# A change to a kernel

A Trainium2 kernel in Tile for eight cores. Each change is traced through the code before it is run; then its result is given, and at the end why.

## The inputs

From the reference program:

~~~python
kernel_name = 'mk_sandwich_d2_jaxref_r8_72d48a'
~~~

The reference program's inputs, by name, type and shape, before any split over the cores:

~~~text
L0_attn_x: bfloat16 [8, 512, 128]
L0_attn_ln1_w: bfloat16 [6, 128]
L0_attn_ln1_b: bfloat16 [6, 128]
L0_attn_wq: bfloat16 [6, 128, 128]
L0_attn_wk: bfloat16 [6, 128, 128]
L0_attn_wv: bfloat16 [6, 128, 128]
L0_attn_wo: bfloat16 [6, 128, 128]
L0_attn_bo: bfloat16 [6, 128]
L0_attn_ln2_w: bfloat16 [6, 128]
L0_attn_ln2_b: bfloat16 [6, 128]
L0_attn_w1: bfloat16 [6, 128, 512]
L0_attn_w2: bfloat16 [6, 512, 128]
L0_ffn_W_fc: bfloat16 [512, 128]
L0_ffn_W_proj: bfloat16 [128, 512]
L1_attn_Win: bfloat16 [128, 128]
L1_attn_bin_: bfloat16 [128]
L1_attn_A_log: bfloat16 [128, 64]
L1_attn_B: bfloat16 [128, 64]
L1_attn_C: bfloat16 [128, 64]
L1_attn_Dp: bfloat16 [128]
L1_attn_dt: bfloat16 [128]
L1_attn_Wout: bfloat16 [128, 128]
L1_attn_bout: bfloat16 [128]
L1_ffn_W_r: bfloat16 [128, 128]
L1_ffn_W_k: bfloat16 [128, 128]
L1_ffn_W_v: bfloat16 [128, 128]
L1_ffn_mu_r: bfloat16 [128]
L1_ffn_mu_k: bfloat16 [128]
~~~

## The kernel

This version passes the check below.

~~~python
import math
import numpy as np
import ml_dtypes
import concourse.bass as bass
import concourse.tile as tile
from concourse import mybir
F = mybir.ActivationFunctionType
A = mybir.AluOpType
AX = mybir.AxisListType
BF = mybir.dt.bfloat16
F32 = mybir.dt.float32
F32R = mybir.dt.float32r
DEPTH = 6
NLIM, QLIM = 1.0, 0.1
GROUP = [list(range(8))]
SH = ("core_a", "core_b", "hbm")
def input_shard_spec():
    return {
        "L0_attn_x": (SH, None, None),
        "L1_attn_A_log": (SH, None),
        "L1_attn_B": (SH, None),
        "L1_attn_C": (SH, None),
        "L1_attn_Dp": (SH,),
        "L1_attn_dt": (SH,),
    }
def _spike_thresholds():
    def count(y):
        m, c = 0.0, 0
        for _ in range(5):
            m = 0.9 * m + y - (1.0 if m > 1.0 else 0.0)
            c += m > 1.0
        return c
    th = []
    for k in range(1, 6):
        lo, hi = 0.0, 4.0
        for _ in range(80):
            mid = 0.5 * (lo + hi)
            lo, hi = (lo, mid) if count(mid) >= k else (mid, hi)
        th.append(hi)
    return th
def _consts():
    bf = ml_dtypes.bfloat16
    eye = np.eye(128, dtype=np.float32)
    cen = eye - 1.0 / 128
    blk = np.kron(np.eye(8), np.ones((16, 16))).astype(np.float32)
    small = np.concatenate([eye, cen, blk, 0.5 * cen, np.kron(np.eye(8), np.ones((16, 1)))], axis=1).astype(bf)
    p = np.arange(128)
    f = np.arange(512)
    l = 4 * p[:, None] + np.arange(4)[None, :]
    th = 2 * np.pi * (f + 0.25) / 512
    ang = l[:, :, None] * th[None, None, :]
    fwd = np.stack([np.cos(ang), np.sin(ang)], axis=1).reshape(128, 2 * 4 * 512).astype(bf)
    fp = (np.arange(4)[None, :] * 128 + p[:, None])
    lc = 4 * (np.arange(512) % 128) + np.arange(512) // 128
    ang2 = (2 * np.pi * (fp + 0.25) / 512)[:, :, None] * lc[None, None, :]
    inv = (np.stack([np.cos(ang2), np.sin(ang2)], axis=1) / 512).reshape(128, 2 * 4 * 512).astype(bf)
    return small, fwd, inv
def kernel(tc, ins, outs):
    nc = tc.nc
    small_np, fwd_np, inv_np = _consts()
    small_d = nc.inline_tensor(small_np, name="c_small")
    fwd_d = nc.inline_tensor(fwd_np, name="c_fwd")
    inv_d = nc.inline_tensor(inv_np, name="c_inv")
    TH = _spike_thresholds()
    H2 = range(2)
    with (
        tc.sbuf_pool(name="cst", bufs=1) as cst,
        tc.sbuf_pool(name="wrk", bufs=2) as wrk,
        tc.psum_pool(name="ps", bufs=1) as ps,
        nc.allow_low_precision(reason="bf16 branches"),
        nc.allow_non_contiguous_dma("weights"),
    ):
        V, S, G, T = nc.vector, nc.scalar, nc.gpsimd, nc.tensor
        def mm(out, lhsT, rhs, start=True, stop=True, **k):
            return T.matmul(out, lhsT, rhs, start=start, stop=stop, skip_group_check=True, **k)
        def bank(name, dt=F32, w=512):
            return ps.tile([128, w], dt, name=name, tag="w", bufs=5)
        def bgbank(name, dt=F32, w=512):
            return ps.tile([128, w], dt, name=name, tag="bg", bufs=1)
        def flat(ap):
            return ap.rearrange("p a b -> p (a b)")
        S.preload_act_table_set("natural_log_exp_and_others")
        def D(out, in_):
            nc.sync.dma_start(out=out, in_=in_)
        x0 = cst.tile([128, 4, 128], BF, name="x0")
        D(x0[:], ins["L0_attn_x"][0].rearrange("(p t) c -> p t c", t=4))
        small = cst.tile([128, 520], BF, name="small")
        D(small[:], small_d[:, :])
        I, C, BLK, CH, HB = small[:, 0:128], small[:, 128:256], small[:, 256:384], small[:, 384:512], small[:, 512:520]
        rowsA = cst.tile([12, 128], BF, name="rowsA")
        rowsB = cst.tile([22, 128], BF, name="rowsB")
        wqkv = cst.tile([128, 6, 3, 128], BF, name="wqkv")
        wo2 = cst.tile([128, 6, 5, 128], BF, name="wo2")
        w1 = cst.tile([128, 6, 512], BF, name="w1")
        L = lambda n: ins["L0_attn_" + n]
        D(rowsA[0:6, :], L("ln1_w")[:, :])
        for j, n in enumerate(("wq", "wk", "wv")):
            D(wqkv[:, 0, j, :], L(n)[0])
        D(rowsA[6:12, :], L("ln1_b")[:, :])
        D(rowsB[0:6, :], L("ln2_w")[:, :])
        D(rowsB[6:12, :], L("ln2_b")[:, :])
        D(rowsB[12:18, :], L("bo")[:, :])
        D(wo2[:, 0, 0, :], L("wo")[0])
        D(w1[:, 0, :], L("w1")[0])
        D(wo2[:, 0, 1:5, :], L("w2")[0].rearrange("(b f) c -> f b c", b=4))
        for k, n in enumerate(("L1_attn_bout", "L1_ffn_mu_r", "L1_ffn_mu_k", "L1_attn_bin_")):
            D(rowsB[18 + k:19 + k, :], ins[n][:].unsqueeze(0))
        for j, n in enumerate(("wq", "wk", "wv")):
            D(wqkv[:, 1:6, j, :], L(n)[1:6].rearrange("i p c -> p i c"))
        D(wo2[:, 1:6, 0, :], L("wo")[1:6].rearrange("i p c -> p i c"))
        D(w1[:, 1:6, :], L("w1")[1:6].rearrange("i p c -> p i c"))
        for i in range(1, DEPTH):
            D(wo2[:, i, 1:5, :], L("w2")[i].rearrange("(b f) c -> f b c", b=4))
        binr = cst.tile([1, 128], BF, name="binr")
        D(binr[:], ins["L1_attn_bin_"][:].unsqueeze(0))
        dpr = cst.tile([1, 16], BF, name="dpr")
        D(dpr[:], ins["L1_attn_Dp"][:].unsqueeze(0))
        ssm = cst.tile([8, 3, 2, 64], BF, name="ssm")
        for k, n in enumerate(("A_log", "B", "C")):
            D(ssm[:, k], ins["L1_attn_" + n].rearrange("(h d) n -> d h n", h=2))
        dtt = cst.tile([8, 2], BF, name="dtt")
        D(dtt[:], ins["L1_attn_dt"][:].rearrange("(h d) -> d h", h=2))
        fcw = cst.tile([128, 4, 128], BF, name="fcw")
        D(fcw[:], ins["L0_ffn_W_fc"].rearrange("(b f) c -> f b c", b=4))
        pjw = cst.tile([128, 512], BF, name="pjw")
        D(pjw[:], ins["L0_ffn_W_proj"][:, :])
        sq5 = cst.tile([128, 5, 128], BF, name="sq5")
        for k, n in enumerate(("L1_attn_Win", "L1_attn_Wout", "L1_ffn_W_r", "L1_ffn_W_k", "L1_ffn_W_v")):
            D(sq5[:, k], ins[n][:, :])
        fwd = cst.tile([128, 2, 4, 512], BF, name="fwd")
        D(fwd[:].rearrange("p a b c -> p (a b c)"), fwd_d[:, :])
        inv = cst.tile([128, 2, 4, 512], BF, name="inv")
        D(inv[:].rearrange("p a b c -> p (a b c)"), inv_d[:, :])
        def const(name, v, dt=F32, w=1):
            t = cst.tile([128, w], dt, name=name)
            V.memset(t[:], v)
            return t
        eps = const("eps", 1e-5)
        eps25 = const("eps25", 25e-5)
        eps4 = const("eps4", 4e-5)
        oc = const("oc", 1.0 / 128, BF)
        o1 = const("o1", 1.0, BF, 128)
        nth = cst.tile([128, 5], F32, name="nth")
        for k in range(5):
            V.memset(nth[:, k:k + 1], -float(TH[k]))
        bs = cst.tile([128, 4, 6], F32, name="bs")
        mv = cst.tile([128, 4, 2], F32, name="mv")
        lv0 = cst.tile([128, 4], F32, name="lv0")
        rs0 = cst.tile([128, 4], F32, name="rs0")
        h0 = cst.tile([128, 4, 128], F32R, name="h0")
        for h in H2:
            sl = slice(2 * h, 2 * h + 2)
            for t in (2 * h, 2 * h + 1):
                V.bn_stats(bs[:, t, :], x0[:, t, :])
            for t in (2 * h, 2 * h + 1):
                V.bn_aggr(mv[:, t, :], bs[:, t, :])
            S.activation(lv0[:, sl], mv[:, sl, 1], F.Ln, bias=eps[:, 0:1])
            S.activation(rs0[:, sl], lv0[:, sl], F.Exp, scale=-0.5)
        Ir = cst.tile([128, 128], F32R, name="Ir")
        V.tensor_copy(Ir[:], I)
        for t in range(4):
            V.tensor_scalar(h0[:, t, :], x0[:, t, :], mv[:, t, 0:1], rs0[:, t:t + 1], op0=A.subtract, op1=A.mult)
        Z = [ps.tile([128, 512], F32, name=f"Z{h}", tag="Z", bufs=2) for h in H2]
        def enter():
            for h in H2:
                for t in range(2):
                    mm(Z[h][:, t * 128:t * 128 + 128], h0[:, 2 * h + t, :], Ir[:], start=t == 0)
        enter()
        ZA = [z[:, 0:256] for z in Z]
        def columns(rows, n, name):
            p = bgbank(name + "_p", BF, 1024)
            T.transpose(p[:, 0:n], rows[:], I[0:n, 0:n])
            v = cst.tile([128, n], F32, name=name)
            V.tensor_copy(v[:], p[:, 0:n])
            b = cst.tile([128, n], BF, name=name + "b")
            V.tensor_copy(b[:], p[:, 0:n])
            return v, b
        vA, vAb = columns(rowsA, 12, "vA")
        def ln(h, src, cb=None, out=None, fine=False, e=eps):
            cp = wrk.tile([128, 256], F32 if fine else BF, name="cp", tag=f"cp{h}{fine}")
            sq = wrk.tile([128, 256], BF, name="sq", tag=f"sq{h}")
            def copy():
                if cb is None:
                    V.tensor_copy(cp[:], src)
                else:
                    V.tensor_scalar(cp[:], src, cb, None, op0=A.add)
            if True:
                S.activation(sq[:], src, F.Square, bias=0.0 if cb is None else cb)
                copy()
            else:
                copy()
                V.tensor_tensor(sq[:], cp[:], cp[:], op=A.mult)
            r = bank("lnr")
            for t in range(2):
                mm(r[:, 256 + t:257 + t], sq[:, t * 128:t * 128 + 128], oc[:])
            spare = bank("spare")
            for _ in range(6):
                mm(spare[:, 0:128], I, sq[:, 0:128])
            lv = wrk.tile([128, 2], F32, name="lv", tag=f"lv{h}")
            S.activation(lv[:], r[:, 256:258], F.Ln, bias=e[:, 0:1])
            rs = wrk.tile([128, 2], F32R if fine else BF, name="rs", tag=f"rs{h}{fine}")
            S.activation(rs[:], lv[:], F.Exp, scale=-0.5)
            for t in range(2):
                mm(r[:, t * 128:t * 128 + 128], rs[:, t:t + 1].to_broadcast([128, 128]), Ir[:] if fine else I)
            if out is None:
                out = wrk.tile([128, 256], F32R if fine else BF, name="xn", tag=f"xn{h}{fine}")[:]
            a, b = cp[:], r[:, 0:256]
            if len(out.shape) == 3:
                a, b = (v.rearrange("p (a b) -> p a b", a=2) for v in (a, b))
            V.tensor_tensor(out, a, b, op=A.mult)
            return out
        If = cst.tile([128, 128], F32, name="If")
        G.tensor_copy(If[:], I)
        bqs = cst.tile([128, 6, 4], F32, name="bqs")
        def prep_a(i):
            wf = cst.tile([128, 3, 128], BF, name=f"wf{i}")
            E = V if i == 0 else G
            E.tensor_scalar(flat(wf[:]), flat(wqkv[:, i]), vA[:, i:i + 1], 1.0, op0=A.mult, op1=A.mult)
            pb = bgbank("pq")
            mm(pb[:, 0:1], wqkv[:, i, 0, :], vAb[:, 6 + i:7 + i])
            mm(pb[:, 1:2], wqkv[:, i, 2, :], vAb[:, 6 + i:7 + i])
            sqw = wrk.tile([128, 256], BF, name="sqw")
            G.tensor_tensor(sqw[:], flat(wf[:])[:, 0:256], flat(wf[:])[:, 0:256], op=A.mult)
            bq = bqs[:, i, :]
            V.tensor_copy(bq[:, 0:2], pb[:, 0:2])
            return dict(wf=wf, bq=bq, sqw=sqw)
        def prep_b(i, d, cb):
            E = V if i == 0 else G
            l2w, l2b, bo = vBs[0][:, i:i + 1], vBs[1][:, 6 + i:7 + i], vBs[1][:, 12 + i:13 + i]
            woc = cst.tile([128, 5, 128], BF, name=f"woc{i}")
            smm = wrk.tile([128, 5], F32, name="smm")
            if i == 0:
                sm = wrk.tile([128, 5], F32, name="sm")
                V.tensor_reduce(sm[:], wo2[:, i], axis=AX.X, op=A.add)
                V.tensor_scalar(smm[:], sm[:], 1.0 / 128, None, op0=A.mult)
                V.tensor_tensor(woc[:], wo2[:, i], smm[:].unsqueeze(2).to_broadcast([128, 5, 128]), op=A.subtract)
            else:
                tr = wrk.tile([128, 5, 128], F32, name="tr")
                src, k, at = wo2[:, i], 64, 0
                while k >= 1:
                    dst = tr[:, :, at:at + k]
                    G.tensor_tensor(dst, src[:, :, 0:k], src[:, :, k:2 * k], op=A.add)
                    src, at, k = dst, at + k, k // 2
                G.tensor_scalar(smm[:].unsqueeze(2), src, 1.0 / 128, 1.0, op0=A.mult, op1=A.mult)
                G.tensor_tensor(woc[:], wo2[:, i], smm[:].unsqueeze(2).to_broadcast([128, 5, 128]), op=A.subtract)
            w1f = cst.tile([128, 512], BF, name=f"w1f{i}")
            E.tensor_scalar(w1f[:], w1[:, i], l2w, 0.99, op0=A.mult, op1=A.mult)
            pb = bgbank("pb")
            for k in range(2):
                mm(pb[:, 10 + k:11 + k], d["sqw"][:, k * 128:k * 128 + 128], o1[:, 0:1])
            V.tensor_copy(d["bq"][:, 2:4], pb[:, 10:12])
            for b in range(4):
                mm(pb[:, b:b + 1], w1[:, i, b * 128:b * 128 + 128], l2b)
            b1 = cst.tile([128, 4], F32, name=f"b1{i}")
            V.tensor_scalar(b1[:], pb[:, 0:4], 0.99, None, op0=A.mult)
            bb = wrk.tile([128, 5], BF, name="bb")
            V.tensor_copy(bb[:, 0:4], pb[:, 0:4])
            V.tensor_copy(bb[:, 4:5], d["bq"][:, 1:2])
            mm(pb[:, 8:9], woc[:, 0, :], bb[:, 4:5], stop=False)
            mm(pb[:, 8:9], C, bo, start=False)
            for b in range(4):
                mm(pb[:, 9:10], woc[:, 1 + b, :], bb[:, b:b + 1], start=b == 0, stop=b == 3)
            cbs = cst.tile([128, 2], F32, name=f"cbs{i}")
            if cb is None:
                V.tensor_copy(cbs[:, 0:1], pb[:, 8:9])
            else:
                V.tensor_tensor(cbs[:, 0:1], pb[:, 8:9], cb, op=A.add)
            V.scalar_tensor_tensor(cbs[:, 1:2], pb[:, 9:10], 0.01, cbs[:, 0:1], op0=A.mult, op1=A.add)
            pt = bgbank("pt", BF, 1024)
            for b in range(4):
                T.transpose(pt[:, b * 128:b * 128 + 128], w1[:, i, b * 128:b * 128 + 128], I)
            w1t = wrk.tile([128, 512], BF, name="w1t")
            S.activation(w1t[:], pt[:, 0:512], F.Copy)
            pl = bgbank("pl")
            for b in range(4):
                mm(pl[:, 0:128], w1t[:, b * 128:b * 128 + 128], woc[:, 1 + b, :], start=b == 0, stop=b == 3)
            lin = cst.tile([128, 128], BF, name=f"lin{i}")
            V.tensor_scalar(lin[:], pl[:, 0:128], l2w, 0.01, op0=A.mult, op1=A.mult)
            d.update(w1f=w1f, woc=woc, b1=b1, lin=lin, ca=cbs[:, 0:1], cf=cbs[:, 1:2])
        P = [prep_a(0)]
        vs = [cst.tile([128, 2, 128], BF, name=f"vs{h}") for h in H2]
        vBs = []
        def layer(i, safe=False, between=None):
            d = P[i]
            wf = d["wf"]
            cb = P[i - 1]["cf"] if i else None
            kq, vp, ek, eq = [], [], [], []
            xs = [ln(h, ZA[h], cb) for h in H2]
            if safe:
                km = wrk.tile([128, 3], F32, name="km")
                for h in H2:
                    kT = bank("kT")
                    mm(kT[:, 0:256], wf[:, 1, :], xs[h])
                    V.tensor_reduce(km[:, h:h + 1], kT[:, 0:256], axis=AX.X, op=A.max, negate=True)
                V.tensor_tensor(km[:, 2:3], km[:, 0:1], km[:, 1:2], op=A.min)
                dk = wrk.tile([128, 128], BF, name="dk")
                V.tensor_scalar(dk[:], I, km[:, 2:3], None, op0=A.mult)
                dq = wrk.tile([128, 128], BF, name="dq")
                V.tensor_scalar(dq[:], I, d["bq"][:, 0:1], None, op0=A.mult)
            for h in H2:
                x = xs[h]
                q, v = bank("kq"), bank("vp")
                kq.append(q), vp.append(v)
                e1 = wrk.tile([128, 256], BF, name="eq", tag=f"eq{h}")
                e2 = wrk.tile([128, 256], BF, name="ek", tag=f"ek{h}")
                eq.append(e1), ek.append(e2)
                def qside():
                    mm(q[:, 256:512], wf[:, 0, :], x, start=h == 0)
                    if safe:
                        qt = bank("qt")
                        for t in range(2):
                            mm(qt[:, t * 128:t * 128 + 128], x[:, t * 128:t * 128 + 128], wf[:, 0, :], start=t == 0)
                            mm(qt[:, t * 128:t * 128 + 128], o1[:], dq[:], start=False)
                        nm = wrk.tile([128, 16], F32, name="nm")
                        V.tensor_reduce(nm[:], qt[:, 0:256].rearrange("p (a b) -> p a b", b=16), axis=AX.X, op=A.max, negate=True)
                        nme = wrk.tile([128, 16, 16], BF, name="nme")
                        V.tensor_copy(nme[:], nm[:].unsqueeze(2).to_broadcast([128, 16, 16]))
                        for t in range(2):
                            mm(q[:, 256 + t * 128:384 + t * 128], flat(nme[:, 8 * t:8 * t + 8, :]), I, start=False)
                    return lambda: S.activation(e1[:], q[:, 256:512], F.Exp, bias=d["bq"][:, 0:1])
                def kside():
                    for t in range(2):
                        mm(q[:, t * 128:t * 128 + 128], x[:, t * 128:t * 128 + 128], wf[:, 1, :], start=h == 1 and t == 0)
                        if safe:
                            mm(q[:, t * 128:t * 128 + 128], o1[:], dk[:], start=False)
                    return lambda: S.activation(e2[:], q[:, 0:256], F.Exp)
                order = (qside, kside) if h == 0 else (kside, qside)
                acts = [f() for f in order]
                for a in acts:
                    a()
                for t in range(2):
                    mm(v[:, t * 128:t * 128 + 128], x[:, t * 128:t * 128 + 128], wf[:, 2, :], start=t == 0)
                V.tensor_copy(flat(vs[h][:]), v[:, 0:256])
            if between is not None:
                between()
            cx = bank("cx")
            for h in H2:
                for t in range(2):
                    mm(cx[:, 0:128], vs[h][:, t, :], ek[h][:, t * 128:t * 128 + 128], start=h == 0 and t == 0)
            for h in H2:
                for t in range(2):
                    mm(cx[:, 128:129], ek[h][:, t * 128:t * 128 + 128], o1[:, 0:1], start=False)
            cm = wrk.tile([128, 128], BF, name="cm")
            V.tensor_tensor(cm[:], cx[:, 0:128], BLK, op=A.mult)
            rk = wrk.tile([128, 1], F32, name="rk")
            V.reciprocal(rk[:], cx[:, 128:129])
            mm(cx[:, 256:384], cm[:], d["woc"][:, 0, :], start=False)
            M = wrk.tile([128, 128], BF, name="M")
            V.tensor_scalar(M[:], cx[:, 256:384], rk[:, 0:1], 1.0, op0=A.mult, op1=A.mult)
            for h in H2:
                for t in range(2):
                    mm(vp[h][:, 256 + 8 * t:264 + 8 * t], eq[h][:, t * 128:t * 128 + 128], HB, start=t == 0)
                r_ = wrk.tile([128, 16], F32, name="rq", tag=f"rq{h}")
                V.reciprocal(r_[:], vp[h][:, 256:272])
                x_ = wrk.tile([128, 16, 16], BF, name="rse", tag=f"rse{h}")
                V.tensor_copy(x_[:], r_[:].unsqueeze(2).to_broadcast([128, 16, 16]))
                for t in range(2):
                    mm(vp[h][:, t * 128:t * 128 + 128], flat(x_[:, 8 * t:8 * t + 8, :]), I, start=False)
                n_ = wrk.tile([128, 256], BF, name="qn", tag=f"qn{h}")
                V.tensor_tensor(n_[:], eq[h][:], vp[h][:, 0:256], op=A.mult)
                mm(ZA[h], M[:], n_[:], start=False)
            xs = [ln(h, ZA[h], d["ca"]) for h in H2]
            for h in H2:
                x = xs[h]
                hss = []
                for b in range(4):
                    hp = bank("hp")
                    mm(hp[:, 0:256], d["w1f"][:, b * 128:b * 128 + 128], x)
                    hs = wrk.tile([128, 256], BF, name="hs", tag=f"hs{h}", bufs=4)
                    if b == 1 or (b == 3 and h == 0):
                        V.tensor_scalar(hs[:], hp[:, 0:256], d["b1"][:, b:b + 1], 0.0, op0=A.add, op1=A.max)
                    else:
                        S.activation(hs[:], hp[:, 0:256], F.Relu, bias=d["b1"][:, b:b + 1])
                    hss.append(hs)
                mm(ZA[h], d["lin"][:], x, start=False)
                for b in range(4):
                    mm(ZA[h], d["woc"][:, 1 + b, :], hss[b][:], start=False)
        def first():
            vBs.extend(columns(rowsB, 22, "vB"))
            prep_b(0, P[0], None)
        for i in range(DEPTH):
            layer(i, between=first if i == 0 else None)
            if i + 1 < DEPTH:
                P.append(prep_a(i + 1))
                prep_b(i + 1, P[i + 1], P[i]["cf"])
        g4 = cst.tile([128, 4], F32, name="g4")
        gb = cst.tile([128, 6], F32, name="gb")
        G.tensor_tensor(gb[:], bqs[:, :, 0], bqs[:, :, 0], op=A.mult)
        V.tensor_reduce(g4[:, 0:1], gb[:], axis=AX.X, op=A.max)
        V.tensor_reduce(g4[:, 1:2], bqs[:, :, 2:4], axis=AX.XY, op=A.max)
        V.tensor_scalar(g4[:, 2:3], g4[:, 0:1], 1.0 / QLIM**2, None, op0=A.mult)
        V.scalar_tensor_tensor(g4[:, 3:4], g4[:, 1:2], 128.0 / NLIM**2, g4[:, 2:3], op0=A.mult, op1=A.max)
        gp = bgbank("gp")
        T.transpose(gp[0:1, 0:128], g4[:, 3:4], If[:])
        g1 = cst.tile([1, 2], F32, name="g1")
        V.tensor_reduce(g1[:, 0:1], gp[0:1, 0:128], axis=AX.X, op=A.max)
        gi = cst.tile([1, 1], mybir.dt.int32, name="gi")
        V.tensor_scalar(gi[:], g1[:, 0:1], 1.0, None, op0=A.is_gt)
        def transposed(src, n, name, dt=BF):
            p = bgbank(name + "_p", BF, 1024)
            for k in range(n):
                T.transpose(p[:, k * 128:k * 128 + 128], src(k), I)
            o = cst.tile([128, n * 128], dt, name=name)
            S.activation(o[:], p[:, 0:n * 128], F.Copy)
            return o
        fcT = transposed(lambda k: fcw[:, k, :], 4, "fcT", F32R)
        pjT = transposed(lambda k: pjw[:, k * 128:k * 128 + 128], 4, "pjT", F32R)
        s4 = transposed(lambda k: sq5[:, (0, 2, 3, 4)[k], :], 4, "s4")
        winT, wrT, wkT, wvT = (s4[:, k * 128:k * 128 + 128] for k in range(4))
        po = bgbank("po")
        mm(po[:, 0:128], sq5[:, 1, :], C)
        mm(po[:, 128:129], C, vBs[1][:, 18:19], start=False)
        mm(po[:, 256:384], o1[0:1, :], binr[:], start=False)
        woutT = cst.tile([128, 128], BF, name="woutT")
        V.tensor_copy(woutT[:], po[:, 0:128])
        boutc = cst.tile([128, 1], F32, name="boutc")
        V.tensor_copy(boutc[:], po[:, 128:129])
        binb = cst.tile([128, 128], BF, name="binb")
        V.tensor_copy(binb[:], po[:, 256:384])
        mixes = []
        for k, wt in ((19, wrT), (20, wkT)):
            a = cst.tile([128, 128], BF, name=f"mixa{k}")
            V.tensor_scalar(a[:], wt, vBs[0][:, k:k + 1], None, op0=A.mult)
            om = cst.tile([128, 1], F32, name=f"om{k}")
            V.tensor_scalar(om[:], vBs[0][:, k:k + 1], -1.0, 1.0, op0=A.mult, op1=A.add)
            b = cst.tile([128, 128], BF, name=f"mixb{k}")
            V.tensor_scalar(b[:], wt, om[:, 0:1], None, op0=A.mult)
            mixes.append((a, b))
        a1 = cst.tile([8, 2, 64], F32, name="a1")
        S.activation(a1[:], ssm[:, 0], F.Exp, scale=-1.0)
        dtb = dtt[:].unsqueeze(2).to_broadcast([8, 2, 64])
        ld = cst.tile([8, 2, 2, 64], F32, name="ld")
        V.tensor_tensor(ld[:, 0], a1[:], dtb, op=A.mult)
        cb = cst.tile([8, 2, 64], F32, name="cb")
        V.tensor_tensor(cb[:], ssm[:, 1], ssm[:, 2], op=A.mult)
        V.tensor_tensor(ld[:, 1], cb[:], dtb, op=A.mult)
        lt_p = bgbank("lt_p")
        for k in range(2):
            T.transpose(lt_p[:, 8 * k:8 * k + 8], ld[:, k].rearrange("d h n -> d (h n)"), If[0:8, 0:8])
        lt = cst.tile([128, 16], F32, name="lt")
        V.tensor_copy(lt[:], lt_p[:, 0:16])
        io = cst.tile([128, 128], F32, name="io")
        G.iota(io[:], [[4, 128]], base=0, channel_multiplier=0, allow_small_or_imprecise_dtypes=True)
        pw = cst.tile([128, 8, 128], F32, name="pw")
        G.tensor_tensor(pw[:], lt[:, 0:8].unsqueeze(2).to_broadcast([128, 8, 128]), io[:].unsqueeze(1).to_broadcast([128, 8, 128]), op=A.mult)
        pwe = cst.tile([128, 8, 128], F32R, name="pwe")
        for k in range(4):
            S.activation(pwe[:, 2 * k:2 * k + 2], pw[:, 2 * k:2 * k + 2], F.Exp, scale=-1.0)
        wq4 = cst.tile([128, 8, 2, 4], F32R, name="wq4")
        V.tensor_scalar(wq4[:].rearrange("p a b c -> p (a b c)"), io[:, 0:64], 0.0, None, op0=A.mult)
        eq4 = cst.tile([128, 4, 8], F32, name="eq4")
        for q in range(4):
            S.activation(eq4[:, q, :], lt[:, 0:8], F.Exp, scale=-float(q))
        for hh in range(2):
            sl = slice(64 * hh, 64 * hh + 64)
            for q in range(4):
                V.tensor_tensor(wq4[sl, :, hh, q], eq4[sl, q, :], lt[sl, 8:16], op=A.mult)
        kk_p = bgbank("kk_p")
        for dd in range(8):
            mm(kk_p[:, dd * 8:dd * 8 + 8], pwe[:, dd, :], wq4[:, dd].rearrange("p a b -> p (a b)"))
        kk = cst.tile([128, 4, 16], BF, name="kk")
        V.tensor_copy(kk[:].rearrange("p q (h d) -> p d h q", h=2), kk_p[:, 0:64].rearrange("p (d h q) -> p d h q", h=2, q=4))
        kf_p = bgbank("kf_p")
        for cs in range(2):
            for fb in range(4):
                sl = slice((cs * 4 + fb) * 16, (cs * 4 + fb) * 16 + 16)
                for q in range(4):
                    mm(kf_p[:, sl], fwd[:, cs, q, fb * 128:fb * 128 + 128], kk[:, q, :], start=q == 0, stop=q == 3 and cs == 1)
                if cs == 0:
                    mm(kf_p[:, sl], o1[0:1, :], dpr[:], start=False)
        kmine = cst.tile([128, 128], BF, name="kmine")
        V.tensor_copy(kmine[:], kf_p[:, 0:128])
        kall = cst.tile([128, 8, 128], BF, name="kall")
        with tc.collective(replica_groups=GROUP, shared_outs=[kall[:]], sems=1) as cc:
            (rk_,) = cc.sems
            n_ = cc.remote_dma_broadcast_einops(kall[:], kmine[:], remote_sem=rk_, repeat="R p f -> S p R f")
            cc.wait_inc(rk_, n_, acquire=[kall[:]])
        kv = kall[:].rearrange("p r (s d) -> p s r d", s=8)
        KRR = cst.tile([128, 4, 2, 128], BF, name="KRR")
        KII = cst.tile([128, 4, 2, 128], BF, name="KII")
        for cs in H2:
            G.tensor_copy(KRR[:, :, cs, :].rearrange("p s (r d) -> p s r d", r=8), kv[:, 0:4])
            G.tensor_copy(KII[:, :, cs, :].rearrange("p s (r d) -> p s r d", r=8), kv[:, 4:8])
        xt_p = bgbank("xt_p", BF, 1024)
        for t in range(4):
            T.transpose(xt_p[:, t * 128:t * 128 + 128], x0[:, t, :], I)
        x0T = cst.tile([128, 512], BF, name="x0T")
        V.tensor_copy(x0T[:], xt_p[:, 0:512])
        unsafe = nc.values_load(gi[0:1, 0:1], min_val=0, max_val=1)
        with tc.If(unsafe > 0):
            enter()
            for i in range(DEPTH):
                layer(i, safe=True)
        def keep(k, h, dt=F32R):
            return cst.tile([128, 256], dt, name=f"t{k}_{h}")[:]
        t1, t2, t3, XA = [], [], [], []
        for h in H2:
            t1.append(ln(h, ZA[h], P[5]["cf"], keep(1, h), fine=True))
            x = ps.tile([128, 512], F32, name=f"X{h}", tag="Z", bufs=2)
            mm(x[:, 0:256], C, x0T[:, h * 256:h * 256 + 256], stop=False)
            mm(x[:, 0:256], Ir[:], t1[h], start=False)
            XA.append(x[:, 0:256])
        h2s = [[], []]
        zs = [ln(h, XA[h], fine=True) for h in H2]
        for h in H2:
            z = zs[h]
            for b in range(4):
                hp = bank("hp2")
                mm(hp[:, 0:256], fcT[:, b * 128:b * 128 + 128], z)
                h2 = wrk.tile([128, 256], F32R, name="h2", tag=f"h2{h}", bufs=4)
                hr = wrk.tile([128, 256], F32, name="hr", tag=f"hr{h}")
                S.activation(hr[:], hp[:, 0:256], F.Relu)
                (G if b == 1 else V).tensor_tensor(h2[:], hr[:], hr[:], op=A.mult)
                h2s[h].append(h2)
        yp = [bank("yp") for h in H2]
        cn = [bank("cnt") for h in H2]
        for h in H2:
            for b in range(4):
                mm(yp[h][:, 0:256], pjT[:, b * 128:b * 128 + 128], h2s[h][b][:], start=b == 0, stop=b == 3)
        for k in range(5):
            for h in H2:
                sk = wrk.tile([128, 256], BF, name="sk", tag=f"sk{h}", bufs=3)
                if h == 0:
                    V.tensor_scalar(sk[:], yp[h][:, 0:256], float(TH[k]), None, op0=A.is_gt)
                else:
                    S.activation(sk[:], yp[h][:, 0:256], F.Sign, bias=nth[:, k:k + 1])
                mm(cn[h][:, 0:256], (C, CH)[h], sk[:], start=k == 0, stop=k == 4)
        for h in H2:
            t2.append(ln(h, cn[h][:, 0:256], None, keep(2, h), e=eps25))
            mm(XA[h], Ir[:], t2[h], start=False)
        u = wrk.tile([128, 4, 128], BF, name="u")
        zs = [ln(h, XA[h]) for h in H2]
        for h in H2:
            z = zs[h]
            up = bank("up")
            for t in range(2):
                mm(up[:, t * 128:t * 128 + 128], z[:, t * 128:t * 128 + 128], winT, start=t == 0)
            V.tensor_tensor(u[:, 2 * h:2 * h + 2], up[:, 0:256].rearrange("p (a b) -> p a b", a=2), binb[:].unsqueeze(1).to_broadcast([128, 2, 128]), op=A.add)
        ufs = [bank("uf") for g in H2]
        for g in H2:
            for fb in range(2):
                for cs in range(2):
                    at = (2 * fb + cs) * 128
                    for t in range(4):
                        f0 = (2 * g + fb) * 128
                        mm(ufs[g][:, at:at + 128], fwd[:, cs, t, f0:f0 + 128], u[:, t, :], start=t == 0 and fb == 0 and cs == 0)
        yts = [bank("yt") for h in H2]
        for g in H2:
            p = ufs[g]
            us = wrk.tile([128, 2, 2, 128], BF, name="us")
            S.activation(us[:].rearrange("p a b c -> p (a b c)"), p[:], F.Copy)
            pa = wrk.tile([128, 2, 2, 128], BF, name="pa")
            pb = wrk.tile([128, 2, 2, 128], BF, name="pb")
            V.tensor_tensor(pa[:], us[:], KRR[:, 2 * g:2 * g + 2], op=A.mult)
            V.tensor_tensor(pb[:], us[:], KII[:, 2 * g:2 * g + 2], op=A.mult)
            yr = wrk.tile([128, 2, 128], BF, name="yr")
            yi = wrk.tile([128, 2, 128], BF, name="yi")
            V.tensor_tensor(yr[:], pa[:, :, 0], pb[:, :, 1], op=A.subtract)
            V.tensor_tensor(yi[:], pa[:, :, 1], pb[:, :, 0], op=A.add)
            for cs, y in ((0, yr), (1, yi)):
                for h in H2:
                    for fb in range(2):
                        mm(yts[h][:, 0:256], y[:, fb, :], inv[:, cs, 2 * g + fb, h * 256:h * 256 + 256], start=g == 0 and cs == 0 and fb == 0)
        for h in H2:
            ys = wrk.tile([128, 256], BF, name="ys", tag=f"ys{h}")
            S.activation(ys[:], yts[h][:, 0:256], F.Copy)
            op_ = bank("op")
            mm(op_[:, 0:256], woutT[:], ys[:])
            t3.append(ln(h, op_[:, 0:256], boutc[:, 0:1], keep(3, h)))
            mm(XA[h], Ir[:], t3[h], start=False)
        z3 = wrk.tile([128, 4, 130], BF, name="z3")
        V.memset(z3[:, 3, 0:2], 0.0)
        for h in H2:
            ln(h, XA[h], None, z3[:, 2 * h:2 * h + 2, 2:130])
        cur = lambda s: z3[:, s, 2:130]
        prv = lambda s: z3[:, s - 1, 2:130] if s else z3[:, 3, 1:129]
        (ra, rb), (ka, kb) = mixes
        mine = [cst.tile([128, 256], BF, name=f"mine{h}") for h in H2]
        bsb, rps, ovs, st = [None, None], [None, None], [None, None], [None, None]
        for h in (1, 0):
            fo = bgbank("fo")
            for t in range(2):
                dst = fo[:, t * 128:t * 128 + 128]
                mm(dst, I, x0[:, 2 * h + t, :], start=t == 0)
                for tk in (t1, t2, t3):
                    mm(dst, tk[h][:, t * 128:t * 128 + 128], Ir[:], start=False)
            b_ = wrk.tile([128, 256], F32, name="bsb", tag=f"bsb{h}")
            S.activation(b_[:], fo[:, 0:256], F.Copy)
            bsb[h] = b_
        for h in (1, 0):
            rp, kp = bank("rp"), bank("kp")
            rps[h] = rp
            for t in range(2):
                s_ = 2 * h + t
                dst = kp[:, t * 128:t * 128 + 128]
                mm(dst, ka[:], cur(s_), start=t == 0)
                mm(dst, kb[:], prv(s_), start=False)
            for t in range(2):
                s_ = 2 * h + t
                dst = rp[:, t * 128:t * 128 + 128]
                mm(dst, cur(s_), ra[:], start=t == 0)
                mm(dst, prv(s_), rb[:], start=False)
            k2 = wrk.tile([128, 256], BF, name="k2", tag=f"k2{h}")
            kr = wrk.tile([128, 256], BF, name="kr", tag=f"kr{h}")
            S.activation(kr[:], kp[:, 0:256], F.Relu)
            V.tensor_tensor(k2[:], kr[:], kr[:], op=A.mult)
            rg = wrk.tile([128, 256], F32, name="rg", tag=f"rg{h}")
            S.activation(rg[:], rp[:, 0:256], F.Tanh, scale=0.5)
            vv = bank("vv")
            for t in range(2):
                mm(vv[:, t * 128:t * 128 + 128], k2[:, t * 128:t * 128 + 128], wvT, start=t == 0)
            ov = wrk.tile([128, 2, 128], F32, name="ov", tag=f"ov{h}")
            V.scalar_tensor_tensor(flat(ov[:]), rg[:], 1.0, vv[:, 0:256], op0=A.add, op1=A.mult)
            ovs[h] = ov
        S.preload_act_table_set("natural_log_exp_and_others")
        for h in (1, 0):
            ov = ovs[h]
            b6 = wrk.tile([128, 2, 6], F32, name="b6", tag=f"b6{h}")
            m2 = wrk.tile([128, 2, 2], F32, name="m2", tag=f"m2{h}")
            for t in range(2):
                V.bn_stats(b6[:, t, :], ov[:, t, :])
            for t in range(2):
                V.bn_aggr(m2[:, t, :], b6[:, t, :])
            l_ = wrk.tile([128, 2], F32, name="l4", tag=f"l4{h}")
            S.activation(l_[:], m2[:, :, 1], F.Ln, bias=eps4[:, 0:1])
            r_ = wrk.tile([128, 2], F32, name="r4", tag=f"r4{h}")
            S.activation(r_[:], l_[:], F.Exp, scale=-0.5)
            t4 = cst.tile([128, 2, 128], F32, name=f"t4_{h}")
            for t in range(2):
                V.tensor_scalar(t4[:, t, :], ov[:, t, :], m2[:, t, 0:1], r_[:, t:t + 1], op0=A.subtract, op1=A.mult)
            V.tensor_tensor(mine[h][:], flat(t4[:]), bsb[h][:], op=A.add)
        every = [cst.tile([128, 8, 256], BF, name=f"every{h}") for h in H2]
        with tc.collective(replica_groups=GROUP, shared_outs=[every[1][:], every[0][:]], sems=2) as cc:
            n_ = [cc.remote_dma_broadcast_einops(every[h][:], mine[h][:], remote_sem=cc.sems[h], repeat="R p f -> S p R f") for h in (1, 0)]
            for h in (1, 0):
                cc.wait_inc(cc.sems[h], n_[1 - h], acquire=[every[h][:]])
        for h in (1, 0):
            nc.sync.dma_start(out=outs[0].rearrange("b (p t) c -> p b t c", t=4)[:, :, 2 * h:2 * h + 2, :], in_=every[h][:].rearrange("p r (t c) -> p r t c", t=2))
~~~

## The check

Each version is built for the chip and then run in the instruction-level simulator with its race detector on. The run must end, and the outputs must be finite and agree with the reference within bounds. A version can fail by a data race, a semaphore race, a deadlock, NaN or inf, wrong values, a read of memory that it has not written, or a refusal by the build. The simulator fills memory that was never written with NaN and refuses most reads of bytes that still belong to an earlier tile. Tile gives a tile its slot at its first write; tiles of one tag take their slots in the order in which the code first writes them, while other ready work may be reordered; a deadlock over slots is found when the kernel is built.

## Change 1, to the kernel above

~~~diff
--- before.py
+++ after.py
@@ -486,149 +486,154 @@
             T.transpose(xt_p[:, t * 128:t * 128 + 128], x0[:, t, :], I)
         x0T = cst.tile([128, 512], BF, name="x0T")
         V.tensor_copy(x0T[:], xt_p[:, 0:512])
+        kept = {(k, h): cst.tile([128, 256], F32R, name=f"t{k}_{h}") for k in (1, 2, 3) for h in H2}
+        mine = [cst.tile([128, 256], BF, name=f"mine{h}") for h in H2]
+        def keep(k, h):
+            return kept[k, h][:]
+        def rest():
+            t1, t2, t3, XA = [], [], [], []
+            for h in H2:
+                t1.append(ln(h, ZA[h], P[5]["cf"], keep(1, h), fine=True))
+                x = ps.tile([128, 512], F32, name=f"X{h}", tag="Z", bufs=2)
+                mm(x[:, 0:256], C, x0T[:, h * 256:h * 256 + 256], stop=False)
+                mm(x[:, 0:256], Ir[:], t1[h], start=False)
+                XA.append(x[:, 0:256])
+            h2s = [[], []]
+            zs = [ln(h, XA[h], fine=True) for h in H2]
+            for h in H2:
+                z = zs[h]
+                for b in range(4):
+                    hp = bank("hp2")
+                    mm(hp[:, 0:256], fcT[:, b * 128:b * 128 + 128], z)
+                    h2 = wrk.tile([128, 256], F32R, name="h2", tag=f"h2{h}", bufs=4)
+                    hr = wrk.tile([128, 256], F32, name="hr", tag=f"hr{h}")
+                    S.activation(hr[:], hp[:, 0:256], F.Relu)
+                    (G if b == 1 else V).tensor_tensor(h2[:], hr[:], hr[:], op=A.mult)
+                    h2s[h].append(h2)
+            yp = [bank("yp") for h in H2]
+            cn = [bank("cnt") for h in H2]
+            for h in H2:
+                for b in range(4):
+                    mm(yp[h][:, 0:256], pjT[:, b * 128:b * 128 + 128], h2s[h][b][:], start=b == 0, stop=b == 3)
+            for k in range(5):
+                for h in H2:
+                    sk = wrk.tile([128, 256], BF, name="sk", tag=f"sk{h}", bufs=3)
+                    if h == 0:
+                        V.tensor_scalar(sk[:], yp[h][:, 0:256], float(TH[k]), None, op0=A.is_gt)
+                    else:
+                        S.activation(sk[:], yp[h][:, 0:256], F.Sign, bias=nth[:, k:k + 1])
+                    mm(cn[h][:, 0:256], (C, CH)[h], sk[:], start=k == 0, stop=k == 4)
+            for h in H2:
+                t2.append(ln(h, cn[h][:, 0:256], None, keep(2, h), e=eps25))
+                mm(XA[h], Ir[:], t2[h], start=False)
+            u = wrk.tile([128, 4, 128], BF, name="u")
+            zs = [ln(h, XA[h]) for h in H2]
+            for h in H2:
+                z = zs[h]
+                up = bank("up")
+                for t in range(2):
+                    mm(up[:, t * 128:t * 128 + 128], z[:, t * 128:t * 128 + 128], winT, start=t == 0)
+                V.tensor_tensor(u[:, 2 * h:2 * h + 2], up[:, 0:256].rearrange("p (a b) -> p a b", a=2), binb[:].unsqueeze(1).to_broadcast([128, 2, 128]), op=A.add)
+            ufs = [bank("uf") for g in H2]
+            for g in H2:
+                for fb in range(2):
+                    for cs in range(2):
+                        at = (2 * fb + cs) * 128
+                        for t in range(4):
+                            f0 = (2 * g + fb) * 128
+                            mm(ufs[g][:, at:at + 128], fwd[:, cs, t, f0:f0 + 128], u[:, t, :], start=t == 0 and fb == 0 and cs == 0)
+            yts = [bank("yt") for h in H2]
+            for g in H2:
+                p = ufs[g]
+                us = wrk.tile([128, 2, 2, 128], BF, name="us")
+                S.activation(us[:].rearrange("p a b c -> p (a b c)"), p[:], F.Copy)
+                pa = wrk.tile([128, 2, 2, 128], BF, name="pa")
+                pb = wrk.tile([128, 2, 2, 128], BF, name="pb")
+                V.tensor_tensor(pa[:], us[:], KRR[:, 2 * g:2 * g + 2], op=A.mult)
+                V.tensor_tensor(pb[:], us[:], KII[:, 2 * g:2 * g + 2], op=A.mult)
+                yr = wrk.tile([128, 2, 128], BF, name="yr")
+                yi = wrk.tile([128, 2, 128], BF, name="yi")
+                V.tensor_tensor(yr[:], pa[:, :, 0], pb[:, :, 1], op=A.subtract)
+                V.tensor_tensor(yi[:], pa[:, :, 1], pb[:, :, 0], op=A.add)
+                for cs, y in ((0, yr), (1, yi)):
+                    for h in H2:
+                        for fb in range(2):
+                            mm(yts[h][:, 0:256], y[:, fb, :], inv[:, cs, 2 * g + fb, h * 256:h * 256 + 256], start=g == 0 and cs == 0 and fb == 0)
+            for h in H2:
+                ys = wrk.tile([128, 256], BF, name="ys", tag=f"ys{h}")
+                S.activation(ys[:], yts[h][:, 0:256], F.Copy)
+                op_ = bank("op")
+                mm(op_[:, 0:256], woutT[:], ys[:])
+                t3.append(ln(h, op_[:, 0:256], boutc[:, 0:1], keep(3, h)))
+                mm(XA[h], Ir[:], t3[h], start=False)
+            z3 = wrk.tile([128, 4, 130], BF, name="z3")
+            V.memset(z3[:, 3, 0:2], 0.0)
+            for h in H2:
+                ln(h, XA[h], None, z3[:, 2 * h:2 * h + 2, 2:130])
+            cur = lambda s: z3[:, s, 2:130]
+            prv = lambda s: z3[:, s - 1, 2:130] if s else z3[:, 3, 1:129]
+            (ra, rb), (ka, kb) = mixes
+            bsb, rps, ovs, st = [None, None], [None, None], [None, None], [None, None]
+            for h in (1, 0):
+                fo = bgbank("fo")
+                for t in range(2):
+                    dst = fo[:, t * 128:t * 128 + 128]
+                    mm(dst, I, x0[:, 2 * h + t, :], start=t == 0)
+                    for tk in (t1, t2, t3):
+                        mm(dst, tk[h][:, t * 128:t * 128 + 128], Ir[:], start=False)
+                b_ = wrk.tile([128, 256], F32, name="bsb", tag=f"bsb{h}")
+                S.activation(b_[:], fo[:, 0:256], F.Copy)
+                bsb[h] = b_
+            for h in (1, 0):
+                rp, kp = bank("rp"), bank("kp")
+                rps[h] = rp
+                for t in range(2):
+                    s_ = 2 * h + t
+                    dst = kp[:, t * 128:t * 128 + 128]
+                    mm(dst, ka[:], cur(s_), start=t == 0)
+                    mm(dst, kb[:], prv(s_), start=False)
+                for t in range(2):
+                    s_ = 2 * h + t
+                    dst = rp[:, t * 128:t * 128 + 128]
+                    mm(dst, cur(s_), ra[:], start=t == 0)
+                    mm(dst, prv(s_), rb[:], start=False)
+                k2 = wrk.tile([128, 256], BF, name="k2", tag=f"k2{h}")
+                kr = wrk.tile([128, 256], BF, name="kr", tag=f"kr{h}")
+                S.activation(kr[:], kp[:, 0:256], F.Relu)
+                V.tensor_tensor(k2[:], kr[:], kr[:], op=A.mult)
+                rg = wrk.tile([128, 256], F32, name="rg", tag=f"rg{h}")
+                S.activation(rg[:], rp[:, 0:256], F.Tanh, scale=0.5)
+                vv = bank("vv")
+                for t in range(2):
+                    mm(vv[:, t * 128:t * 128 + 128], k2[:, t * 128:t * 128 + 128], wvT, start=t == 0)
+                ov = wrk.tile([128, 2, 128], F32, name="ov", tag=f"ov{h}")
+                V.scalar_tensor_tensor(flat(ov[:]), rg[:], 1.0, vv[:, 0:256], op0=A.add, op1=A.mult)
+                ovs[h] = ov
+            S.preload_act_table_set("natural_log_exp_and_others")
+            for h in (1, 0):
+                ov = ovs[h]
+                b6 = wrk.tile([128, 2, 6], F32, name="b6", tag=f"b6{h}")
+                m2 = wrk.tile([128, 2, 2], F32, name="m2", tag=f"m2{h}")
+                for t in range(2):
+                    V.bn_stats(b6[:, t, :], ov[:, t, :])
+                for t in range(2):
+                    V.bn_aggr(m2[:, t, :], b6[:, t, :])
+                l_ = wrk.tile([128, 2], F32, name="l4", tag=f"l4{h}")
+                S.activation(l_[:], m2[:, :, 1], F.Ln, bias=eps4[:, 0:1])
+                r_ = wrk.tile([128, 2], F32, name="r4", tag=f"r4{h}")
+                S.activation(r_[:], l_[:], F.Exp, scale=-0.5)
+                t4 = wrk.tile([128, 2, 128], F32, name="t4", tag=f"t4{h}")
+                for t in range(2):
+                    V.tensor_scalar(t4[:, t, :], ov[:, t, :], m2[:, t, 0:1], r_[:, t:t + 1], op0=A.subtract, op1=A.mult)
+                V.tensor_tensor(mine[h][:], flat(t4[:]), bsb[h][:], op=A.add)
         unsafe = nc.values_load(gi[0:1, 0:1], min_val=0, max_val=1)
-        with tc.If(unsafe > 0):
+        with tc.If(unsafe < 1) as cmp:
+            rest()
+        with cmp.Else():
             enter()
             for i in range(DEPTH):
                 layer(i, safe=True)
-        def keep(k, h, dt=F32R):
-            return cst.tile([128, 256], dt, name=f"t{k}_{h}")[:]
-        t1, t2, t3, XA = [], [], [], []
-        for h in H2:
-            t1.append(ln(h, ZA[h], P[5]["cf"], keep(1, h), fine=True))
-            x = ps.tile([128, 512], F32, name=f"X{h}", tag="Z", bufs=2)
-            mm(x[:, 0:256], C, x0T[:, h * 256:h * 256 + 256], stop=False)
-            mm(x[:, 0:256], Ir[:], t1[h], start=False)
-            XA.append(x[:, 0:256])
-        h2s = [[], []]
-        zs = [ln(h, XA[h], fine=True) for h in H2]
-        for h in H2:
-            z = zs[h]
-            for b in range(4):
-                hp = bank("hp2")
-                mm(hp[:, 0:256], fcT[:, b * 128:b * 128 + 128], z)
-                h2 = wrk.tile([128, 256], F32R, name="h2", tag=f"h2{h}", bufs=4)
-                hr = wrk.tile([128, 256], F32, name="hr", tag=f"hr{h}")
-                S.activation(hr[:], hp[:, 0:256], F.Relu)
-                (G if b == 1 else V).tensor_tensor(h2[:], hr[:], hr[:], op=A.mult)
-                h2s[h].append(h2)
-        yp = [bank("yp") for h in H2]
-        cn = [bank("cnt") for h in H2]
-        for h in H2:
-            for b in range(4):
-                mm(yp[h][:, 0:256], pjT[:, b * 128:b * 128 + 128], h2s[h][b][:], start=b == 0, stop=b == 3)
-        for k in range(5):
-            for h in H2:
-                sk = wrk.tile([128, 256], BF, name="sk", tag=f"sk{h}", bufs=3)
-                if h == 0:
-                    V.tensor_scalar(sk[:], yp[h][:, 0:256], float(TH[k]), None, op0=A.is_gt)
-                else:
-                    S.activation(sk[:], yp[h][:, 0:256], F.Sign, bias=nth[:, k:k + 1])
-                mm(cn[h][:, 0:256], (C, CH)[h], sk[:], start=k == 0, stop=k == 4)
-        for h in H2:
-            t2.append(ln(h, cn[h][:, 0:256], None, keep(2, h), e=eps25))
-            mm(XA[h], Ir[:], t2[h], start=False)
-        u = wrk.tile([128, 4, 128], BF, name="u")
-        zs = [ln(h, XA[h]) for h in H2]
-        for h in H2:
-            z = zs[h]
-            up = bank("up")
-            for t in range(2):
-                mm(up[:, t * 128:t * 128 + 128], z[:, t * 128:t * 128 + 128], winT, start=t == 0)
-            V.tensor_tensor(u[:, 2 * h:2 * h + 2], up[:, 0:256].rearrange("p (a b) -> p a b", a=2), binb[:].unsqueeze(1).to_broadcast([128, 2, 128]), op=A.add)
-        ufs = [bank("uf") for g in H2]
-        for g in H2:
-            for fb in range(2):
-                for cs in range(2):
-                    at = (2 * fb + cs) * 128
-                    for t in range(4):
-                        f0 = (2 * g + fb) * 128
-                        mm(ufs[g][:, at:at + 128], fwd[:, cs, t, f0:f0 + 128], u[:, t, :], start=t == 0 and fb == 0 and cs == 0)
-        yts = [bank("yt") for h in H2]
-        for g in H2:
-            p = ufs[g]
-            us = wrk.tile([128, 2, 2, 128], BF, name="us")
-            S.activation(us[:].rearrange("p a b c -> p (a b c)"), p[:], F.Copy)
-            pa = wrk.tile([128, 2, 2, 128], BF, name="pa")
-            pb = wrk.tile([128, 2, 2, 128], BF, name="pb")
-            V.tensor_tensor(pa[:], us[:], KRR[:, 2 * g:2 * g + 2], op=A.mult)
-            V.tensor_tensor(pb[:], us[:], KII[:, 2 * g:2 * g + 2], op=A.mult)
-            yr = wrk.tile([128, 2, 128], BF, name="yr")
-            yi = wrk.tile([128, 2, 128], BF, name="yi")
-            V.tensor_tensor(yr[:], pa[:, :, 0], pb[:, :, 1], op=A.subtract)
-            V.tensor_tensor(yi[:], pa[:, :, 1], pb[:, :, 0], op=A.add)
-            for cs, y in ((0, yr), (1, yi)):
-                for h in H2:
-                    for fb in range(2):
-                        mm(yts[h][:, 0:256], y[:, fb, :], inv[:, cs, 2 * g + fb, h * 256:h * 256 + 256], start=g == 0 and cs == 0 and fb == 0)
-        for h in H2:
-            ys = wrk.tile([128, 256], BF, name="ys", tag=f"ys{h}")
-            S.activation(ys[:], yts[h][:, 0:256], F.Copy)
-            op_ = bank("op")
-            mm(op_[:, 0:256], woutT[:], ys[:])
-            t3.append(ln(h, op_[:, 0:256], boutc[:, 0:1], keep(3, h)))
-            mm(XA[h], Ir[:], t3[h], start=False)
-        z3 = wrk.tile([128, 4, 130], BF, name="z3")
-        V.memset(z3[:, 3, 0:2], 0.0)
-        for h in H2:
-            ln(h, XA[h], None, z3[:, 2 * h:2 * h + 2, 2:130])
-        cur = lambda s: z3[:, s, 2:130]
-        prv = lambda s: z3[:, s - 1, 2:130] if s else z3[:, 3, 1:129]
-        (ra, rb), (ka, kb) = mixes
-        mine = [cst.tile([128, 256], BF, name=f"mine{h}") for h in H2]
-        bsb, rps, ovs, st = [None, None], [None, None], [None, None], [None, None]
-        for h in (1, 0):
-            fo = bgbank("fo")
-            for t in range(2):
-                dst = fo[:, t * 128:t * 128 + 128]
-                mm(dst, I, x0[:, 2 * h + t, :], start=t == 0)
-                for tk in (t1, t2, t3):
-                    mm(dst, tk[h][:, t * 128:t * 128 + 128], Ir[:], start=False)
-            b_ = wrk.tile([128, 256], F32, name="bsb", tag=f"bsb{h}")
-            S.activation(b_[:], fo[:, 0:256], F.Copy)
-            bsb[h] = b_
-        for h in (1, 0):
-            rp, kp = bank("rp"), bank("kp")
-            rps[h] = rp
-            for t in range(2):
-                s_ = 2 * h + t
-                dst = kp[:, t * 128:t * 128 + 128]
-                mm(dst, ka[:], cur(s_), start=t == 0)
-                mm(dst, kb[:], prv(s_), start=False)
-            for t in range(2):
-                s_ = 2 * h + t
-                dst = rp[:, t * 128:t * 128 + 128]
-                mm(dst, cur(s_), ra[:], start=t == 0)
-                mm(dst, prv(s_), rb[:], start=False)
-            k2 = wrk.tile([128, 256], BF, name="k2", tag=f"k2{h}")
-            kr = wrk.tile([128, 256], BF, name="kr", tag=f"kr{h}")
-            S.activation(kr[:], kp[:, 0:256], F.Relu)
-            V.tensor_tensor(k2[:], kr[:], kr[:], op=A.mult)
-            rg = wrk.tile([128, 256], F32, name="rg", tag=f"rg{h}")
-            S.activation(rg[:], rp[:, 0:256], F.Tanh, scale=0.5)
-            vv = bank("vv")
-            for t in range(2):
-                mm(vv[:, t * 128:t * 128 + 128], k2[:, t * 128:t * 128 + 128], wvT, start=t == 0)
-            ov = wrk.tile([128, 2, 128], F32, name="ov", tag=f"ov{h}")
-            V.scalar_tensor_tensor(flat(ov[:]), rg[:], 1.0, vv[:, 0:256], op0=A.add, op1=A.mult)
-            ovs[h] = ov
-        S.preload_act_table_set("natural_log_exp_and_others")
-        for h in (1, 0):
-            ov = ovs[h]
-            b6 = wrk.tile([128, 2, 6], F32, name="b6", tag=f"b6{h}")
-            m2 = wrk.tile([128, 2, 2], F32, name="m2", tag=f"m2{h}")
-            for t in range(2):
-                V.bn_stats(b6[:, t, :], ov[:, t, :])
-            for t in range(2):
-                V.bn_aggr(m2[:, t, :], b6[:, t, :])
-            l_ = wrk.tile([128, 2], F32, name="l4", tag=f"l4{h}")
-            S.activation(l_[:], m2[:, :, 1], F.Ln, bias=eps4[:, 0:1])
-            r_ = wrk.tile([128, 2], F32, name="r4", tag=f"r4{h}")
-            S.activation(r_[:], l_[:], F.Exp, scale=-0.5)
-            t4 = cst.tile([128, 2, 128], F32, name=f"t4_{h}")
-            for t in range(2):
-                V.tensor_scalar(t4[:, t, :], ov[:, t, :], m2[:, t, 0:1], r_[:, t:t + 1], op0=A.subtract, op1=A.mult)
-            V.tensor_tensor(mine[h][:], flat(t4[:]), bsb[h][:], op=A.add)
+            rest()
         every = [cst.tile([128, 8, 256], BF, name=f"every{h}") for h in H2]
         with tc.collective(replica_groups=GROUP, shared_outs=[every[1][:], every[0][:]], sems=2) as cc:
             n_ = [cc.remote_dma_broadcast_einops(every[h][:], mine[h][:], remote_sem=cc.sems[h], repeat="R p f -> S p R f") for h in (1, 0)]
~~~

### Trace

1. The hunks, in order.
   a. Before the branch, `kept` (six `cst` tiles, F32R `[128, 256]`) and `mine` (two BF tiles) are created.
   b. `keep(k, h)` now returns a view of a `kept` tile.
   c. The tail from `t1` to the write of `mine` becomes `rest()`. It uses tags `w`, `bg` and `Z` in PSUM and the `wrk` tags.
   d. `t4` moves from `cst` to `wrk`, tag `t4{h}`.
   e. `If(unsafe > 0)` becomes `If(unsafe < 1)` with `rest()`, followed by `Else` with `enter()`, six safe layers and `rest()`.
   f. The collective and the output DMAs stay after the branch.

2. The condition. `gi` is written by `V.tensor_scalar(gi[:], g1[:, 0:1], 1.0, None, op0=A.is_gt)`, so it is 0 or 1, and it is loaded with `min_val=0, max_val=1`. `unsafe < 1` is true for 0, the safe data. That path runs `rest()` alone. For 1, the path is re-entry, layers, then `rest()`. Each path computes what the old one did, and `with cmp.Else():` directly follows its If.

3. New names and closures. `rest()` reads `P[5]["cf"]`, `ZA`, `x0T`, `fcT`, `pjT`, `mixes`, `KRR`, `KII` and `binb`, all bound before the branch. `t1, t2, t3, XA` are fresh lists per call, so the second trace does not append to the first's lists. `st` and `rps` are local too. The loop variable `h` inside `rest()` is local and does not disturb the outer code.

4. `kept` and `mine`. Does the second `rest()` meet a bufs=1 slot conflict here? Both are allocated once and written in both branches under the same tile, so no second slot is requested. `mine[h]` is read after the branch by the broadcast, and either path writes all 256 columns of it. Had `keep` stayed inside, `t1_0` would have been allocated twice in `cst`; hoisting it avoids that.

5. Space. `t4` was two `cst` tiles of 2 x 128 x 4 = 1024 bytes. In `wrk` with bufs=2 it is two tags x 2 x 1024, so growth is 2 KiB per partition. The large residents are `fwd` and `inv` at 8 KiB each, `wo2` at 7.5 KiB, `w1` at 6 KiB, and the per-layer folded weights; this small growth needs no full sum.

6. Tag `w`, 5 banks. In the If branch, `bank(...)` tiles of the earlier layers have all their accessors before the branch, so they release. Within `rest()` the live set is `yp` x2, `cn` x2 plus an `ln` temporary, as before. Tiles made inside one branch are used only there. Tag `bg` with one bank: `xt_p` is last read by `V.tensor_copy(x0T...)`, before the branch; `fo` for h=1 is released by the copy to `bsb`, then h=0 takes it. No tile crosses from the first trace of `rest()` into the second.

7. Tag `Z`, 2 banks. `Z = [ps.tile(..., name=f"Z{h}", tag="Z", bufs=2) for h in H2]` gives Z0 and Z1, first written by the first `enter()`. These hold both slots on reaching the branch. In `rest()`, `x = ps.tile([128, 512], F32, name=f"X{h}", tag="Z", bufs=2)` requests a slot of the same tag at its first write, `mm(x[:, 0:256], C, ...)`.

8. When can X0 get that slot in the old code? All accesses of Z0 were the layers, the If body, and `t1.append(ln(0, ZA[0], ...))`. After that `ln` nothing touches Z0, so it is released and X0 takes its bank; Z1 likewise for X1.

9. In the new code, which accesses of Z0 exist? The If branch has the `ln(0, ZA[0], ...)` of the first `rest()`. Then the Else branch has `enter()` writing `Z[h][:, t * 128:...]`, six layers with `mm(ZA[h], ..., start=False)`, and another `ln(h, ZA[h], ...)`. They use the same tile objects, because `enter` and `layer` close over the original `Z` and `ZA`. A tile's release depends on all of its accessors, so Z0's release comes after the Else branch's last use.

10. Following the first trip in the If branch: the `ln` reads Z0, then X0's first matmul needs a free `Z` slot. Slots: Z0 held, Z1 held, count 2 of 2. Release of Z0 needs Else accesses; release of Z1 needs them too. The If contents are scheduled as one discrete unit and cannot interleave with instructions outside, so the Else accesses cannot come before X0. X0 waits for a release that stands behind it: a cycle over slots, on every schedule.

11. Could the branches being exclusive close this? At run time only one body executes, so sharing would be physically sensible. Nothing printed ends Z0's life separately per branch; the tile is one object with accessors in both. A branch-aware allocator would have to release Z0 in the If and still hold it at the start of the Else, and no printed line requests that. No third bank exists in the tag either: 5 + 1 + 2 = 8 banks fill PSUM.

12. In the Else trip `rest()` is the last user of Z0 and Z1. X0 and X1 of the If branch would be released by their last use, `ln(h, XA[h], None, z3...)`, in that branch.

13. Engine legality. The moved instructions keep their engines and operands. `t4` stays SBUF F32, and GpSimd's `h2` multiply reads SBUF `hr`. The Trainium skill's PSUM page rules out GpSimd operands in PSUM, and none appears. The bank start flags are unchanged: `enter()` starts each Z bank with `start=t == 0`, clearing the written bits of that bank, and the second column block overwrites.

14. Weighing. Values, conditions, `kept`, `mine` and space hold. The one fault is certain if releases follow all traced accessors: X0 in the If branch needs a bank still owned by Z0, which the later Else branch uses. The build should find this as a slot deadlock before any simulation. The remaining doubt is whether liveness is handled per branch.

Verdict before the run: it deadlocks (chance of passing: 14 in 100).

### Result

The version deadlocked.

~~~text
concourse.bass_interp.DeadlockException: Deadlock detected!
Tile X0_1923 (needed by I-1924, InstMatmult from kernel.py::75) is waiting for a slot of tag 'Z' of pool 'ps' (bufs=2); all of that tag's slots are held by Z0_201, Z1_202.
Tile fo_2360 (needed by I-2361, InstMatmult from kernel.py::75) is waiting for a slot of tag 'bg' of pool 'ps' (bufs=1); all of that tag's slots are held by fo_2349.
If the tiles on a line above must be live at the same time, raise bufs= for their tag or give some of them another tag.
Core 0, ins I-1925, InstMatmult from kernel.py::75 deadlocked waiting for instruction I-1924, InstMatmult from kernel.py::75 to start in instruction I-1925
Core 0, ins I-1948, InstMatmult from kernel.py::75 deadlocked waiting for instruction I-1924, InstMatmult from kernel.py::75 to start in instruction I-1948
Core 0, ins I-1952, InstActivation from kernel.py::188 deadlocked waiting for instruction I-1925, InstMatmult from kernel.py::75 to complete in instruction I-1952
Core 0, ins I-1953, InstTensorCopy from kernel.py::184 deadlocked waiting for instruction I-1952, InstActivation from kernel.py::188 to complete in instruction I-1953
Core 0, ins I-1955, InstMatmult from kernel.py::75 deadlocked waiting for instruction I-1952, InstActivation from kernel.py::188 to complete in instruction I-1955
Core 0, ins I-1956, InstMatmult from kernel.py::75 deadlocked waiting for instruction I-1952, InstActivation from kernel.py::188 to complete in instruction I-1956
Core 0, ins I-1958, InstMatmult from kernel.py::75 deadlocked waiting for instruction I-1952, InstActivation from 
~~~

## Trying a fix

Steps 7 to 10 found this fault: X0_1923 needs a slot of tag 'Z' (bufs=2) held by Z0_201 and Z1_202, which the Else arm still uses. The fo_2360 line likely follows from the stalled chain feeding fo_2349. The repair must avoid a third bank; writing X into the dead Z tile does.

~~~diff
--- before.py
+++ after.py
@@ -495,5 +495,5 @@
             for h in H2:
                 t1.append(ln(h, ZA[h], P[5]["cf"], keep(1, h), fine=True))
-                x = ps.tile([128, 512], F32, name=f"X{h}", tag="Z", bufs=2)
+                x = Z[h]
                 mm(x[:, 0:256], C, x0T[:, h * 256:h * 256 + 256], stop=False)
                 mm(x[:, 0:256], Ir[:], t1[h], start=False)
~~~

Each arm now asks for no new slot of tag 'Z'. The matmul with C starts afresh after the fine ln has read Z[h], and the Else arm's enter() starts its banks itself, so values stay. PSUM stays at 5 + 1 + 2 banks; SBUF is unchanged by the patch. The remaining risk is a hidden fault in tiles reused by both arms, such as kept, mine and the wrk tags, or in the collective after the join. Chance of passing: 80 in 100.

The patched version passed the check.

The run confirms that no slot cycle is left and that the outputs stay within bounds; the patched version was not run on a chip. For one set of inputs only one arm runs, so the values of the other arm rest on the reading. The patch cures the fault and keeps the whole change. It gives up separate X tiles: the `C` matmul waits for the last read of `Z[h]`, a wait that the old X tile had too. The run does not show separately why `fo` stood in the message.

## Why change 1 failed

The deciding rule is that a tile's release depends on all its accessors, and that an arm is scheduled as one unit. In the passing kernel the tail came once, after the If, so `ln(h, ZA[h], ...)` was the last use of each Z tile and X could take a freed bank.

On a chip. The build stops while the instructions are being ordered, so no program exists and nothing reaches a chip.

The trace in hindsight. Steps 8 to 10 decided it. Step 6 is false in "`yp` x2, `cn` x2 plus an `ln` temporary": `yp` is last read at k=4, before that `ln`, and `ln` opens two tiles of tag `w`, `lnr` and `spare`; two `cn` plus these makes 4 of 5. Step 8's list of all accesses of Z0 leaves out the first `enter()`, which step 7 names; the conclusion of step 8 stands. The first result settles the doubt of steps 11 and 14: liveness was not split by arm.

To carry over. When a tail that takes slots of a tag is copied into both arms of a conditional, check whether an older tile of that tag is still accessed in the other arm: its slot is not free in the first arm.
